# A change to a kernel

A Trainium2 kernel in raw Bass. Each change is traced through the code before it is run; then its result is given, and at the end why.

## The inputs

From the reference program:

~~~python
kernel_name = 'mk_decoder_preln_d1_seqx_r8_7b2801'
~~~

The reference program's inputs, by name, type and shape:

~~~text
x: float32 [128, 64, 128]
ctx_1024: float32 [128, 64, 128]
L0_attn_Wq: float32 [128, 128]
L0_attn_Wk: float32 [8, 128]
L0_attn_Wv: float32 [8, 128]
L0_xattn_Wi0: float32 [512, 256]
L0_xattn_Wh0: float32 [512, 128]
L0_xattn_bi0: float32 [512]
L0_xattn_bh0: float32 [512]
L0_xattn_Wi1: float32 [512, 128]
L0_xattn_Wh1: float32 [512, 128]
L0_xattn_bi1: float32 [512]
L0_xattn_bh1: float32 [512]
L0_xattn_Wq: float32 [128, 128]
L0_xattn_Wo: float32 [128, 256]
L0_xattn_bo: float32 [128]
L0_ffn_router_W: float32 [128, 8]
L0_ffn_router_b: float32 [8]
L0_ffn_W1: float32 [8, 128, 512]
L0_ffn_b1: float32 [8, 512]
L0_ffn_W2: float32 [8, 512, 128]
L0_ffn_b2: float32 [8, 128]
~~~

## The kernel

This version passes the check below. Parts that the changes do not touch are left out, as marked.

~~~python
from contextlib import ExitStack
import concourse.bass as bass
from concourse import mybir
F32 = mybir.dt.float32
F16 = mybir.dt.float16
BF16 = mybir.dt.bfloat16
I32 = mybir.dt.int32
U32 = mybir.dt.uint32
ALU = mybir.AluOpType
ACT = mybir.ActivationFunctionType
AX = mybir.AxisListType
P = 128
B, T, D = 128, 64, 128
NPAIR = B // 2
NH, DK = 16, 8
HG = 4
EPS = 1e-5
GB = B // 2
GP = GB // 2
NE, FF = 8, 512
FC = FF // P
WIDE = 512 // GP
# ... lines 23 to 26 left out
S = 4096.0
NT = B * T // P + NE
AT_X2, AT_GATE, AT_ROW, ROW = D, 2 * D, 2 * D + 1, 2 * D + 2
NOWHERE = 2 * B * T
REGION = B * T + P
NROWS = NE * REGION + NE * P
RING = 8
WX0, WA0, WH0, WI1, WH1 = 0, 4, 8, 12, 16
def wait(eng, semaphore, value):
    if not (isinstance(value, int) and value <= 0):
        eng.wait_ge(semaphore, value)
def decoder_kernel(nc, x, ctxT, wqT, wkT, wvT, wi0T, wh0T, bi0, bh0, wi1T, wh1T, bi1, bh1,
                   xwq, woT, bo, rw, rb, w1, b1, w2, b2, out):
    x1_dram = nc.dram_tensor("x1_scratch", [B, T, D], F32, kind="Internal").ap()
    xs_dram = nc.dram_tensor("sorted_x", [NROWS, ROW], F32, kind="Internal").ap()
    with ExitStack() as persist:
        block_sems = []
        def sem(name):
            block_sems.append(nc.alloc_semaphore(name=name))
            return block_sems[-1]
        def clear_semaphores():
# ... lines 48 to 52 left out
        ident = sbp("ident", [P, P])
# ... lines 54 to 57 left out
        XA = X[:, :].rearrange("p (t b) -> p t b", b=B)
# ... lines 59 to 64 left out
        KH = sbr("KH", [P, 2, B * T], F16)
        VH = sbr("VH", [P, 2, NPAIR, D], F16)
        XT = sbr("XT", [P, 2, B, T], F16)
        WL = sbr("WL", [P, 20, 2, P], F16)
# ... lines 69 to 71 left out
        II = sbr("II", [P, 64])
# ... lines 73 to 81 left out
        with ExitStack() as c1:
            def sb(name, shape, dt=F32):
                return c1.enter_context(nc.sbuf_tensor(name, shape, dt))
# ... lines 85 to 124 left out
            with nc.Block() as block:
                @block.sync
                def _(sync):
                    sync.dma_start(CT, ctxT).then_inc(s_ctx, 16)
                    sync.dma_start(xwq_sb[:, :], xwq).then_inc(s_wo, 16)
                    sync.dma_start(wo_sb[:, :, :], woT.rearrange("(a p) n -> p a n", a=2)).then_inc(s_wo, 16)
# ... lines 131 to 133 left out
                    sync.dma_start(bo_sb[:, :], bo.rearrange("(p a) -> p a", a=1)).then_inc(s_wo, 16)
# ... lines 135 to 137 left out
                def _(act):
# ... lines 139 to 148 left out
                    for blk in range(20):
                        col = (S0 if blk < 12 else S1) + (8 if blk % 4 == 2 else 0)
                        nc.scalar.activation(WL[:, blk, 0, :], wl32[:, blk * P:(blk + 1) * P], ACT.Copy,
                                             scale=sc[:, col:col + 1]).then_inc(a_w, 1)
# ... lines 153 to 163 left out
                def _(pool):
                    pool.memset(bb[:, :, :], 0.0).then_inc(s_bz, 1)
                    pool.memset(ident[:, :], 0.0).then_inc(s_const, 1)
# ... lines 167 to 181 left out
                def _(pe):
                    pe.wait_ge(s_const, 9)
                    pe.wait_ge(v_mx, 8)
                    nc.tensor.transpose(psS[0:8, 0:P], mx[:, :], ident[:, :]).then_inc(p_sc, 1)
# ... lines 186 to 188 left out
                    for c in range(16):
# ... lines 190 to 195 left out
                        for n in range(4):
                            mm = nc.tensor.matmul(psV[:, c % 2, n * P:(n + 1) * P],
                                                  CT[:, (4 * c + n) * P:(4 * c + n + 1) * P], wo_sb[:, 0, :],
                                                  start=True, stop=True)
                        mm.then_inc(p_v, 1)
                @block.vector
                def _(dve):
# ... lines 203 to 221 left out
                    nc.vector.tensor_scalar(dg[:, :], ident[0:8, 0:8], mxr[:, 0:1], None, ALU.mult).then_inc(v_sc, 1)
                    dve.wait_ge(p_sc, 2)
                    n = 2
                    def step(ins):
                        nonlocal n
                        n += 1
                        ins.then_inc(v_sc, 1)
                        dve.wait_ge(v_sc, n)
# ... lines 230 to 242 left out
                    nc.vector.tensor_reduce(pm[:, :], ident[:, :].rearrange("p (h k) -> p h k", h=2), AX.X,
                                            ALU.add).then_inc(v_pm, 1)
# ... lines 245 to 249 left out
                    nc.vector.tensor_reduce(par[:, 0:1], ident[0:64, 0:64:2], AX.X, ALU.add).then_inc(v_b, 1)
                    nc.vector.tensor_reduce(par[:, 1:2], ident[0:64, 1:64:2], AX.X, ALU.add).then_inc(v_b, 1)
# ... lines 252 to 274 left out
                    for blk in range(20):
                        col = (S0 if blk < 12 else S1) + (8 if blk % 4 == 2 else 0)
# ... lines 277 to 294 left out
        with ExitStack() as c2:
            def sb(name, shape, dt=F32):
                return c2.enter_context(nc.sbuf_tensor(name, shape, dt))
# ... lines 298 to 369 left out
            with nc.Block() as block:
                @block.tensor
                def _(pe):
                    pe.wait_ge(v_c, 5)
                    pe.wait_ge(v_w2, QA + 2)
                    def split3(out, w, x, first=0):
                        for k, (a, b) in enumerate(((0, 0), (1, 0), (0, 1))):
                            mm = nc.tensor.matmul(out, w(a), x(b), start=(k == 0), stop=(k == 2))
                        return mm
                    def scores(n, u):
                        for a in range(QA):
                            for b in range(2):
                                for g in range(4):
                                    mm = nc.tensor.matmul(
# ... lines 384 to 388 left out
                    def step(i, u):
                        if has(i + 2):
                            n = i + 2
                            pe.wait_ge(v_xn, n + 1)
                            wait(pe, v_qs, n)
                            wait(pe, v_vb, n - 1)
                            nc.tensor.transpose(psK[:, 0:P], xn[:, u, :], ident[:, :]).then_inc(p_xt, 1)
                        if has(i + 1):
                            n = i + 1
                            pe.wait_ge(v_qs, n + 1)
                            wait(pe, v_sub, n)
                            scores(n, 1 - u).then_inc(p_s, 1)
                        if has(i - 1):
                            n = i - 1
                            pe.wait_ge(a_o, n + 1)
                            wait(pe, v_y, 2 * n)
                            if has(i) and not has(i + 1):
                                pe.wait_ge(v_sub, i + 1)
                            for k in range(4):
                                c0 = 256 + k % 2 * P
                                mm = nc.tensor.transpose(psSc[:, k // 2, c0:c0 + P], pv[:, k * P:(k + 1) * P], ident[:, :])
                            mm.then_inc(p_ot, 1)
                        if has(i):
                            pe.wait_ge(a_ex, i + 1)
                            for hp in range(8):
                                mm = nc.tensor.transpose(psT[:, hp // 4, (hp % 4) * P:(hp % 4 + 1) * P],
                                                         pr[:, u, 2 * hp:2 * hp + 2, :].rearrange("p h k -> p (h k)"),
                                                         ident[:, :])
                                if hp % 4 == 3:
                                    mm.then_inc(p_pt, 1)
# ... lines 419 to 425 left out
                        if has(i + 1):
                            wait(pe, v_vb, i + 1)
                            for b in range(2):
                                for h in range(2):
                                    mm = split3(psK[64 * h:64 * h + 64, 2 * P + DK * b:2 * P + DK * (b + 1)],
                                                lambda k: xh[:, 1 - u, k, 64 * b:64 * b + 64], lambda k: wvs[:, k, :])
                            mm.then_inc(p_v, 1)
                        elif has(i + 2):
                            pe.sem_inc(p_v, 1)
                        if has(i):
                            pe.wait_ge(v_vb, i + 1)
                            for half in range(2):
                                pe.wait_ge(a_pt, 2 * i + half + 1)
                                for w, c0 in ((VB[:, u, :, :, :], 0), (ob[:, :, :, :], 256)):
                                    for j in range(4):
                                        mm = nc.tensor.matmul(psT[32 * j:32 * j + 32, 0, c0 + half * P:c0 + (half + 1) * P],
                                                              w.rearrange("p a b d -> p (a b d)"), prT[:, 4 * half + j, :],
                                                              start=True, stop=True)
                            mm.then_inc(p_o, 1)
                    run_steps(pe, step)
                @block.scalar
                def _(act):
# ... lines 448 to 455 left out
                    def step(i, u):
                        if has(i - 1):
                            n = i - 1
                            act.wait_ge(p_o, n + 1)
                            wait(act, p_ot, n)
                            nc.scalar.activation(pv[:, :], psT[:, 0, :], ACT.Copy).then_inc(a_o, 1)
                        if has(i + 2):
                            n = i + 2
                            act.wait_ge(p_xt, n + 1)
                            nc.scalar.activation(xh[:, u, 0, :], psK[:, 0:P], ACT.Copy, scale=S).then_inc(a_xh, 1)
                        if has(i):
                            wait(act, p_o, i)
                            for k in range(2):
                                act.wait_ge(p_pt, 2 * i + k + 1)
                                nc.scalar.activation(prT[:, 4 * k:4 * k + 4, :].rearrange("p n t -> p (n t)"),
                                                     psT[:, k, :], ACT.Copy).then_inc(a_pt, 1)
                        if has(i + 2):
                            n = i + 2
                            act.wait_ge(p_q, n + 1)
                            wait(act, v_qs, n)
                            nc.scalar.activation(hq[:, :], psQ[:, :], ACT.Copy, scale=lo[:, 0:1]).then_inc(a_hq, 1)
                            act.wait_ge(p_v, i + 3)
                            nc.scalar.activation(hk[:, :], psK[:, P:2 * P], ACT.Copy, scale=lo[:, 1:2]).then_inc(a_hq, 1)
                        if has(i + 1):
                            act.wait_ge(v_sub, i + 2)
                            pn = pr[:, 1 - u, :, :].rearrange("p h k -> p (h k)")
                            nc.scalar.activation(pn, pn, ACT.Exp, scale=s2[:, 3:4]).then_inc(a_ex, 1)
                    run_steps(act, step)
                @block.vector
                def _(dve):
                    nc.vector.tensor_copy(
                        wrep[:, 0:QA, :, :, :].rearrange("p a g r d -> p (a g) r d"),
                        wq_sb[:, :].rearrange("p (h d) -> p h d", d=DK).unsqueeze(2).broadcast_to([P, NH, 4, DK])).then_inc(v_c, 1)
                    nc.vector.tensor_copy(
                        wrep[:, QA, :, :, :].rearrange("p g r d -> p (g r) d"),
                        wk_sb[:, :].unsqueeze(1).broadcast_to([P, 16, DK])).then_inc(v_c, 1)
                    nc.vector.tensor_reduce(m4[:, :], ident[:, :].rearrange("p (g r d) -> p r g d", g=4, r=4),
                                            AX.XY, ALU.add).then_inc(v_c, 1)
                    for b in range(2):
                        nc.vector.tensor_copy(ob[:, b, :, :], pm[:, :].unsqueeze(2).broadcast_to([P, 2, DK])).then_inc(v_c, 1)
# ... lines 496 to 504 left out
                    nc.vector.tensor_tensor(lo[:, 0:1], m4[:, 2:3], m4[:, 3:4], ALU.add).then_inc(v_c, 1)
                    nc.vector.tensor_tensor(lo[:, 1:2], m4[:, 1:2], m4[:, 3:4], ALU.add).then_inc(v_c, 1)
# ... lines 507 to 514 left out
                    nc.vector.tensor_scalar(sd[:, :], mv[:, :, 1], EPS, None, ALU.add).then_inc(v_st, 1)
# ... lines 516 to 528 left out
                    def step(i, u):
# ... lines 530 to 534 left out
                        if has(i + 3):
                            n = i + 3
                            wait(dve, p_xt, n - 1)
                            wait(dve, v_x1, i - 1)
                            nc.vector.tensor_scalar(xn[:, 1 - u, :], X[:, bass.ds(n * D, D)], mvf[:, bass.ds(n * 2, 1)],
                                                    rs[:, bass.ds(n, 1)], ALU.subtract, ALU.mult).then_inc(v_xn, 1)
                        if has(i - 2):
                            if not has(i + 3):
                                dve.wait_ge(v_x1, i - 1)
                            nc.vector.bn_stats(x1_stf[:, bass.ds((i - 2) * 6, 6)],
                                               X[:, bass.ds((i - 2) * D, D)]).then_inc(v_x1st, 1)
# ... lines 546 to 570 left out
                        if has(i + 1):
                            n = i + 1
                            dve.wait_ge(v_m, n + 1)
                            wait(dve, p_pt, 2 * (n - 1))
# ... lines 575 to 584 left out
                        if has(i + 1):
                            n = i + 1
                            dve.wait_ge(p_v, n + 2)
                            wait(dve, p_o, n - 1)
# ... lines 589 to 593 left out
                        if has(i - 1):
# ... lines 595 to 597 left out
                            nc.vector.tensor_tensor(xrow, xrow, yv[:, :, :].rearrange("p (g a) d -> p a g d", g=4),
                                                    ALU.add).then_inc(v_x1, 1)
# ... lines 600 to 603 left out
        with ExitStack() as c3:
            def sb(name, shape, dt=F32):
                return c3.enter_context(nc.sbuf_tensor(name, shape, dt))
# ... lines 607 to 610 left out
            psX = c3.enter_context(nc.psum_tensor("psX", [P, 2, 512], F32))
# ... lines 612 to 621 left out
            with nc.Block() as block:
# ... lines 623 to 627 left out
                def _(pe):
                    for c in range(NC4):
                        if c >= 2:
                            pe.wait_ge(v_xt, c - 1)
                        for n in range(4):
                            pe.wait_ge(v_xn, 4 * c + n + 1)
                            mm = nc.tensor.transpose(psX[:, c % 2, n * P:(n + 1) * P], xn[:, (4 * c + n) % 8, :], ident[:, :])
                        mm.then_inc(p_xt, 1)
# ... lines 636 to 646 left out
                def _(dve):
# ... lines 648 to 650 left out
                    nc.vector.tensor_scalar(sd[:, :], mv[:, :, 1], EPS, None, ALU.add).then_inc(v_st3z, 1)
# ... lines 652 to 668 left out
        with ExitStack() as c4:
            def sb(name, shape, dt=F32):
                return c4.enter_context(nc.sbuf_tensor(name, shape, dt))
# ... lines 672 to 674 left out
            for g in range(2):
# ... lines 676 to 696 left out
                ps = lambda n: c4.enter_context(nc.psum_tensor(f"{n}_{t}", [P, 512], F32))
# ... lines 698 to 738 left out
            with nc.Block() as block:
                @block.tensor
                def _(pe):
                    pe.wait_ge(s_zero, 18)
                    def gates(q, layer, blk, mov, parts=((0, 0), (1, 0), (0, 1))):
                        for j in range(4):
                            for w, m in parts:
                                mm = nc.tensor.matmul(q.z[layer][:, j * GB:(j + 1) * GB], WL[:, blk + j, w, :],
                                                      mov[m], start=False, stop=False, skip_group_check=True)
                        return mm
                    def gates_as_ready(q, layer, blk, mov, ready, t):
                        wait(pe, ready, 2 * t - 1)
                        gates(q, layer, blk, mov, ((0, 0), (1, 0)))
                        wait(pe, ready, 2 * t)
                        return gates(q, layer, blk, mov, ((0, 1),))
                    def bias(q, layer):
# ... lines 755 to 768 left out
                    def half(L, A, lt, at):
                        last = isinstance(at, int) and at == T - 1
                        def scores(n0, n1):
                            for n in range(n0, n1):
                                pair = A.g * GP + n
                                for k in range(2):
                                    mm = nc.tensor.matmul(A.S[:, WIDE * n:WIDE * n + streamed(n)],
# ... lines 776 to 784 left out
                        if A:
# ... lines 786 to 789 left out
                            for k in range(2):
                                mm = nc.tensor.matmul(A.S[0:64, 0:64], A.sm[:, :, k], II[:, :],
                                                      start=(k == 0), stop=(k == 1))
                            mm.then_inc(A.s_st, 1)
# ... lines 794 to 798 left out
                        if A:
                            pe.wait_ge(A.s_pe, at + 1)
                            nc.tensor.transpose(A.S[:, 128:256], A.pe[:, :], ident[:, :]).then_inc(A.s_pt, 1)
                            if not last:
                                early0x(A, at + 1)
                        if A:
# ... lines 805 to 809 left out
                            for n in range(GP):
                                pair = A.g * GP + n
                                for k in range(2):
                                    mm = nc.tensor.matmul(A.M[:, WIDE * n:WIDE * (n + 1)], VH[:, k, pair, :],
                                                          A.pm[:, 2 * n:2 * n + WIDE // 2, :].rearrange("p b k -> p (b k)"),
                                                          start=False, stop=False, skip_group_check=True)
                            mm.then_inc(A.s_mx, 1)
# ... lines 817 to 822 left out
                def _(act):
                    def half(L, A, lt, at):
# ... lines 825 to 828 left out
                        def out_gate(l):
                            act.wait_ge(L.s_tg[l], lt + 1)
                            nc.scalar.activation(L.os[l][:, :], L.gt[l][:, 3, :], ACT.Copy, scale=S / 2,
                                                 bias=S / 2).then_inc(L.s_os[l], 1)
# ... lines 833 to 847 left out
                        if A:
                            act.wait_ge(A.s_ar, at + 1)
                            wait(act, A.s_ao, at)
# ... lines 851 to 854 left out
                def _(pool):
# ... lines 856 to 866 left out
                    def half(L, A, lt, at):
# ... lines 868 to 871 left out
                        if A:
                            pool.wait_ge(A.s_ta, at + 1)
                            pool.tensor_copy(X[:, bass.ds(at * B + A.g * GB, GB)], A.a32[:, :]).then_inc(A.s_ao, 1)
# ... lines 875 to 887 left out
                def _(dve):
                    dve.wait_ge(s_zero, 18)
                    def half(L, A, lt, at):
                        def cell(l):
                            dve.wait_ge(L.s_tg[l], lt + 1)
                            nc.vector.scalar_tensor_tensor(L.u[l][:, 0, :], L.gt[l][:, 1, :], 1.0, L.c[l][:, :],
                                                           ALU.add, ALU.mult).then_inc(L.s_uv[l], 1)
                            nc.vector.scalar_tensor_tensor(L.u[l][:, 1, :], L.gt[l][:, 0, :], 1.0, L.gt[l][:, 2, :],
                                                           ALU.add, ALU.mult).then_inc(L.s_uv[l], 1)
                            dve.wait_ge(L.s_uv[l], 2 * lt + 2)
                            nc.vector.scalar_tensor_tensor(L.c[l][:, :], L.u[l][:, 0, :], 0.5, L.u[l][:, 1, :],
                                                           ALU.mult, ALU.add).then_inc(L.s_c[l], 1)
                        def hidden(l):
                            dve.wait_ge(L.s_tc[l], lt + 1)
                            dve.wait_ge(L.s_os[l], lt + 1)
                            nc.vector.tensor_tensor(L.h[l][:, 0:GB, 0], L.os[l][:, :], L.tc[l][:, :],
                                                    ALU.mult).then_inc(L.s_h[l], 1)
                            nc.vector.tensor_tensor(L.h32[l][:, :], L.os[l][:, :], L.tc[l][:, :],
                                                    ALU.mult).then_inc(L.s_h32[l], 1)
# ... lines 907 to 928 left out
                        if A:
                            dve.wait_ge(A.s_r, at + 1)
                            nc.vector.scalar_tensor_tensor(
                                A.pe[0:64, :].rearrange("p (h s) -> p h s", h=2),
                                A.p[:, :].unsqueeze(1).broadcast_to([64, 2, 64]), A.r[:, 0:1], pmask[:, :, :],
# ... lines 934 to 941 left out
                        if L:
                            hidden(1)
                            hidden_low(1)
                        if A:
                            dve.wait_ge(A.s_mx, at + 1)
                            nc.vector.tensor_reduce(A.ar[:, :].rearrange("p (n b) -> p n b", b=2), A.Mv,
                                                    AX.X, ALU.add).then_inc(A.s_ar, 1)
# ... lines 949 to 957 left out
        with ExitStack() as c5:
            def sb(name, shape, dt=F32):
                return c5.enter_context(nc.sbuf_tensor(name, shape, dt))
# ... lines 961 to 963 left out
            TG = T // NG
            CG = TG // 4
            TOK = sb("TOK", [P, T, ROW])
            XN = TOK[:, :, 0:D]
# ... lines 968 to 974 stand in the diff
            wgt = sb("wgt", [P, NE])
            upper = sb("upper", [P, P])
            st6 = sb("st6c", [P, T, 6])
            mv = sb("mvc", [P, T, 2])
            sd = sb("sdc", [P, T])
            rs = sb("rsc", [P, T])
# ... lines 981 to 992 left out
            cnti = sb("cnti", [P, NE], I32)
            unit = sb("unit", [P, NE])
            end = sb("end", [P, NE])
            slotf = sb("slotf", [P, T])
            slot = sb("slot", [P, T], U32)
            tilestart = sb("tilestart", [P, NT])
# ... lines 999 to 1005 stand in the diff
            v_zt = sem("v_zt")
# ... lines 1007 to 1013 stand in the diff
            ys = sb("ys", [P, 4, D])
            psX = ps("psX5", [P, 2, 512])
            psH = ps("psH", [P, 2, 512])
            psHT = ps("psHT", [P, 2, 512])
# ... lines 1018 to 1020 left out
            s_wf = sem("s_wf")
# ... lines 1022 to 1039 left out
            v_c = sem("v_c5")
            d_sc = sem("d_sc")
            v_tab = sem("v_tab")
            v_gate = sem("v_gate")
            d_x = [sem(f"d_x{u}") for u in range(RING)]
# ... lines 1045 to 1052 stand in the diff
            v_yb = sem("v_yb")
            g_go = sem("g_go")
            d_ys = [sem(f"d_ys{u}") for u in range(4)]
            NCH = T // 4
            out_rows = out.rearrange("b t d -> (b t) d")
            def run_tiles(eng, step):
                head = RING + 6
                for j in range(head):
                    step(j, j % RING)
                body = (NT - 2 - head) // RING * RING
                with eng.Fori(head, head + body - RING + 1, RING) as j:
                    for k in range(RING):
                        step(j + k, (head + k) % RING)
                for j in range(head + body, NT + 1):
                    step(j, j % RING)
            def tile(j):
                return not isinstance(j, int) or 0 <= j < NT
            with nc.Block() as block:
                @block.sync
                def _(sync):
                    for g in range(NG):
                        sync.dma_start(X2[:, TG * g:TG * (g + 1), :], x1_dram[:, TG * g:TG * (g + 1), :]).then_inc(s_x2[g], 16)
                    sync.dma_start(rw_sb[:, :], rw).then_inc(s_rw, 16)
                    sync.dma_start(rbb[:, :], rb.rearrange("(a n) -> a n", a=1).broadcast_to([P, NE])).then_inc(s_rw, 16)
# ... lines 1077 to 1083 stand in the diff
                        wait(sync, d_ys[u % 4], 4 * (j - u % 4) - 16)
                        sync.dma_start(xr[:, u, :], xs_dram[bass.ds(row, P), :]).then_inc(d_x[u], 16)
                    sync.wait_ge(v_zt, 2)
                    for e in range(NE):
                        sync.dma_start(xs_dram[NE * REGION + e * P:NE * REGION + (e + 1) * P, :], zt[:, :]).then_inc(d_z, 16)
                    sync.wait_ge(v_last, 1)
                    for e in range(NE):
                        row = sync.value_load(lasti[0:1, e:e + 1], min_val=0, max_val=NROWS - P)
                        sync.dma_start(xs_dram[bass.ds(row, P), :], zt[:, :]).then_inc(d_z, 16)
                    sync.wait_ge(v_tab, 1)
                    sync.wait_ge(d_z, 16 * 2 * NE)
                    sync.wait_ge(d_sc, 16 * T)
                    def step(j, u):
                        if tile(j):
                            load(j, u)
                    run_tiles(sync, step)
                    for u in range(4):
                        sync.wait_ge(d_ys[u], 4 * NT)
                @block.gpsimd
                def _(pool):
                    pool.memset(zt[:, :], 0.0).then_inc(v_zt, 1)
                    pool.wait_ge(v_zt, 1)
                    pool.memset(zt[:, AT_ROW:].bitcast(I32), NOWHERE).then_inc(v_zt, 1)
# ... lines 1107 to 1110 left out
                    pool.iota(TOK[:, :, AT_ROW:].bitcast(I32), pattern=[[1, T], [0, 1]], base=0,
                              channel_multiplier=T).then_inc(g_c, 1)
                    pool.wait_ge(g_c, 3)
                    for t in range(T):
                        pool.wait_ge(v_slot, t // TG + 1)
                        pool.wait_ge(v_gate, t // TG + 1)
                        pool.indirect_dma_start(xs_dram, bass.IndirectOffsetOnAxis(slot[:, t:t + 1], 0),
                                                TOK[:, t, :], None).then_inc(d_sc, 16)
                    last_row = pool.to_reg(B * T - 1)
                    def store(j, u):
                        pool.wait_ge(v_ys, j + 1)
                        pool.sem_inc(g_go, 1)
                        pool.indirect_dma_start(out_rows, bass.IndirectOffsetOnAxis(
                            xr[:, u, AT_ROW:].bitcast(U32), 0), ys[:, u % 4, :], None,
                            bounds_check=last_row, oob_is_err=False).then_inc(d_ys[u % 4], 16)
                    def step(j, u):
                        if tile(j):
                            store(j, u)
                    run_tiles(pool, step)
                @block.tensor
                def _(pe):
                    def turn_back(g):
                        for c in range(CG * g, CG * (g + 1)):
                            if c >= 2:
                                pe.wait_ge(v_x2, c - 1)
                            for n in range(4):
                                mm = nc.tensor.transpose(psHT[:, c % 2, n * P:(n + 1) * P], XA[:, 4 * c + n, :], ident[:, :])
                            mm.then_inc(p_a, 1)
                    def logits(c):
                        pe.wait_ge(a_t, c + 1)
                        for n in range(4):
                            t = 4 * (c % CG) + n
                            mm = nc.tensor.matmul(psH[:, c // CG % 2, t * NE:(t + 1) * NE], xT[:, c % 2, n * P:(n + 1) * P],
                                                  rw_sb[:, :], start=True, stop=True)
                        mm.then_inc(p_l, 1)
                    def group_logits(g):
                        for c in range(CG * g, CG * (g + 1)):
                            if c >= 2:
                                pe.wait_ge(a_t, c - 1)
                            for n in range(4):
                                pe.wait_ge(v_xn, 4 * c + n + 1)
                                mm = nc.tensor.transpose(psX[:, c % 2, n * P:(n + 1) * P], XN[:, 4 * c + n, :], ident[:, :])
                            mm.then_inc(p_t, 1)
# ... lines 1154 to 1168 left out
                            turn_back(g + 2)
                        ranks(g)
                    def turn(j, u):
                        pe.wait_ge(d_x[u], 2 * (j - u) + 16)
                        wait(pe, a_xt, j - 1)
                        nc.tensor.transpose(psX[:, u % 2, 0:P], xr[:, u, 0:D], ident[:, :]).then_inc(p_xt, 1)
                    def first_column(j):
# ... lines 1176 to 1192 stand in the diff
                                                  start=(c == 0), stop=(c == FC - 1))
                        mm.then_inc(p_y, 1)
                    pe.wait_ge(v_tab, 1)
                    pe.wait_ge(s_wf, 64)
                    turn(0, 0)
                    hidden(0, 0, first_column(0))
                    turn(1, 1)
                    def step(j, u8):
                        u = u8 % 2
                        if tile(j + 1):
                            next_col = first_column(j + 1)
                        if tile(j - 1):
# ... lines 1205 to 1212 stand in the diff
                            output(j - 1, 1 - u, before_col)
                    run_tiles(pe, step)
                @block.scalar
                def _(act):
                    for g in range(NG):
                        act.wait_ge(v_sd, g + 1)
                        gs = slice(TG * g, TG * (g + 1))
# ... lines 1220 to 1225 left out
                            if c >= 2:
                                act.wait_ge(p_l, c - 1)
                            nc.scalar.activation(xT[:, c % 2, :], psX[:, c % 2, :], ACT.Copy).then_inc(a_t, 1)
                    act.wait_ge(v_sub, NG)
# ... lines 1230 to 1250 stand in the diff
                    for e in range(NE):
                        dve.memset(wgt[:, e:e + 1], float(NE - e)).then_inc(v_c, 1)
                        dve.memset(first[:, e:e + 1], float(e * REGION)).then_inc(v_c, 1)
                        dve.memset(base[:, e:e + 1], float(e * REGION)).then_inc(v_c, 1)
                        dve.memset(keep[:, e, 0:1], 0.0).then_inc(v_c, 1)
                        dve.memset(keep[:, e, 1:], 1.0).then_inc(v_c, 1)
                    dve.memset(tilestart[:, :], float(P)).then_inc(v_c, 1)
                    dve.memset(unit[:, :], 1.0).then_inc(v_c, 1)
                    def add_a(g):
                        dve.wait_ge(s_x2[g], 16)
                        for c in range(CG * g, CG * (g + 1)):
                            dve.wait_ge(p_a, c + 1)
                            xc = X2[:, 4 * c:4 * c + 4, :]
                            nc.vector.tensor_tensor(xc, psHT[:, c % 2, :].rearrange("p (t d) -> p t d", d=D), xc,
                                                    ALU.add).then_inc(v_x2, 1)
                    k = 0
                    def step(ins):
                        nonlocal k
                        k += 1
                        ins.then_inc(v_r, 1)
                        dve.wait_ge(v_r, k)
                    def statistics(g):
# ... lines 1273 to 1280 left out
                        nc.vector.tensor_scalar(sd[:, gs], mv[:, gs, 1], EPS, None, ALU.add).then_inc(v_sd, 1)
# ... lines 1282 to 1290 left out
                    def choose(g):
# ... lines 1292 to 1297 left out
                        step(nc.vector.tensor_tensor(one[:, :, :], lg[:, :, :], m1[:, :].unsqueeze(2).broadcast_to(full), ALU.is_equal))
                        step(nc.vector.tensor_tensor(one[:, :, :], one[:, :, :], wgt[:, :].unsqueeze(1).broadcast_to(full), ALU.mult))
                        step(nc.vector.tensor_reduce(m1[:, :], one[:, :, :], AX.X, ALU.max))
                        nc.vector.tensor_tensor(one[:, :, :], one[:, :, :], m1[:, :].unsqueeze(2).broadcast_to(full),
                                                ALU.is_equal).then_inc(v_one, 1)
                    def place(g):
# ... lines 1304 to 1308 left out
                        step(nc.vector.tensor_tensor(tot[:, :, 0], tot[:, :, 0], base[:, :], ALU.add))
                        step(nc.vector.tensor_tensor_scan(cum[:, :, :].rearrange("p e t -> p (e t)"),
                                                          keep[:, :, :].rearrange("p e t -> p (e t)"),
                                                          tot[:, :, :].rearrange("p e t -> p (e t)"), 0.0, ALU.mult, ALU.add))
                        step(nc.vector.tensor_copy(base[:, :], cum[:, :, TG - 1]))
                        step(nc.vector.tensor_tensor(sl[:, :, :], cum[:, :, :].rearrange("p e t -> p t e"), psN, ALU.subtract))
                        step(nc.vector.tensor_tensor(sl[:, :, :], psU, sl[:, :, :], ALU.add))
                        step(nc.vector.tensor_tensor(sl[:, :, :], sl[:, :, :], one[:, :, :], ALU.mult))
                        step(nc.vector.tensor_reduce(slotf[:, gs], sl[:, :, :], AX.X, ALU.add))
                        nc.vector.tensor_copy(slot[:, gs], slotf[:, gs]).then_inc(v_slot, 1)
                        dve.wait_ge(a_eg, g + 1)
                        step(nc.vector.tensor_reduce(m1[:, :], eg[:, :, :], AX.X, ALU.add))
                        nc.vector.reciprocal(TOK[:, gs, AT_GATE], m1[:, :]).then_inc(v_gate, 1)
                    def tables():
                        nc.vector.tensor_copy(lasti[:, :], base[:, :]).then_inc(v_last, 1)
                        step(nc.vector.tensor_tensor(cnt[:, :], base[:, :], first[:, :], ALU.subtract))
                        step(nc.vector.tensor_scalar(cnt[:, :], cnt[:, :], float(P - 1), None, ALU.add))
# ... lines 1326 to 1328 left out
                        step(nc.vector.tensor_tensor_scan(end[:, :], unit[:, :], cnt[:, :], 0.0, ALU.mult, ALU.add))
                        step(nc.vector.tensor_scalar(cnt[:, :], cnt[:, :], -1.0, float(REGION), ALU.mult, ALU.add))
                        step(nc.vector.tensor_tensor_scan(tilestart[:, :], ones[:, 0:NT], tilestart[:, :], -float(P),
                                                          ALU.mult, ALU.add))
                        step(nc.vector.tensor_tensor(past[:, :, :], tilestart[:, :].unsqueeze(2).broadcast_to([P, NT, NE]),
                                                     end[:, :].unsqueeze(1).broadcast_to([P, NT, NE]), ALU.is_ge))
                        step(nc.vector.tensor_reduce(tex[:, :], past[:, :, :], AX.X, ALU.add))
# ... lines 1336 to 1341 stand in the diff
                        nc.vector.tensor_tensor(rtab[:, :], rowf[:, :], tilestart[:, :], ALU.add).then_inc(v_tab, 1)
                    add_a(0)
                    statistics(0)
                    add_a(1)
                    normalise(0)
                    dve.wait_ge(s_rw, 32)
                    dve.wait_ge(v_c, 5 * NE + 2)
                    for g in range(NG):
                        if g + 1 < NG:
                            statistics(g + 1)
                        if g + 2 < NG:
                            add_a(g + 2)
                        choose(g)
                        if g + 1 < NG:
                            normalise(g + 1)
# ... lines 1357 to 1367 stand in the diff
                        nc.vector.tensor_tensor(yb[:, u % 2, :], psY[:, u % 2, 0:P], b2_sb[:, bass.ds(col, D)], ALU.add).then_inc(v_yb, 1)
                    def finish(j, u):
                        dve.wait_ge(v_yb, j + 1)
                        dve.wait_ge(d_x[u], 2 * (j - u) + 16)
                        wait(dve, d_ys[u % 4], 4 * (j - u % 4))
# ... lines 1373 to 1383 stand in the diff
                    run_tiles(dve, tile_step)
def kernel(**inputs):
    import numpy as np
    import concourse.bacc as bacc
    from concourse.bass_utils import run_bass_kernel_spmd
# ... lines 1389 to 1391 left out
    arrays = {
        "x": g["x"], "ctxT": c(ctx.transpose(2, 0, 1).reshape(D, B * T)),
        "wqT": c(g["L0_attn_Wq"].T), "wkT": c(g["L0_attn_Wk"].T), "wvT": c(g["L0_attn_Wv"].T),
        "wi0T": c(g["L0_xattn_Wi0"].T), "wh0T": c(g["L0_xattn_Wh0"].T),
        "bi0": g["L0_xattn_bi0"], "bh0": g["L0_xattn_bh0"],
        "wi1T": c(g["L0_xattn_Wi1"].T), "wh1T": c(g["L0_xattn_Wh1"].T),
        "bi1": g["L0_xattn_bi1"], "bh1": g["L0_xattn_bh1"],
        "xwq": g["L0_xattn_Wq"], "woT": c(g["L0_xattn_Wo"].T), "bo": g["L0_xattn_bo"],
        "rw": g["L0_ffn_router_W"], "rb": g["L0_ffn_router_b"],
        "w1": g["L0_ffn_W1"], "b1": g["L0_ffn_b1"],
        "w2": g["L0_ffn_W2"], "b2": g["L0_ffn_b2"],
    }
    nc = bacc.Bacc("TRN2", target_bir_lowering=False, num_devices=1)
    aps = {}
    feed = {}
    for name, a in arrays.items():
        a = c(a)
        feed[f"in_{name}"] = a
        aps[name] = nc.dram_tensor(f"in_{name}", a.shape, mybir.dt.from_np(a.dtype), kind="ExternalInput").ap()
    o = nc.dram_tensor("out_0", [B, T, D], F32, kind="ExternalOutput").ap()
# ... lines 1412 to 1414 left out
~~~

## The check

Each version is built for the chip and then run in the instruction-level simulator with its race detector on. The run must end, and the outputs must be finite and agree with the reference within bounds. A version can fail by a data race, a semaphore race, a deadlock, NaN or inf, wrong values, a read of memory that it has not written, or a refusal by the build. The simulator fills memory that was never written with NaN and refuses most reads of bytes that still belong to an earlier tile. The race detector takes semaphore waits and drains, with what follows from them, as order. Queue order serves between TensorE's matmuls and transposes, except in the row-tile case below; on another engine it does not order a compute instruction's write after an earlier compute instruction's read, whatever the distance. It also counts as data races, when nothing orders them, two engines on one PSUM bank and 32-partition quadrant, reads included; two matmuls from different row tiles of one tiling mode into one bank and quadrant; and two Pool instructions in which different Q7 cores both read or both write the same 16 partitions, the cores being counted from each operand's start partition. A wait on an engine's compute instruction covers its earlier compute instructions. Most reads of SBUF or PSUM bytes last written under another tensor's name are refused, padding included.

## Change 1, to the kernel above

~~~diff
--- before.py
+++ after.py
@@ -968,7 +968,7 @@
             X2 = TOK[:, :, AT_X2:AT_GATE]
             w1_sb = sb("w1_sb", [P, NE * FF])
             w2_sb = sb("w2_sb", [P, NE * FC * D])
-            b1_sb = sb("b1_sb", [P, NE * FF])
+            b1_sb = sb("b1_sb", [P, NE * FC])
             b2_sb = sb("b2_sb", [P, NE * D])
             rw_sb = sb("rw_sb", [P, NE])
             rbb = sb("rbb", [P, NE])
@@ -999,7 +999,7 @@
             past = sb("past", [P, NT, NE])
             tex = sb("tex", [P, NT])
             rowf = sb("rowf", [P, NT])
-            etab = sb("etab", [P, 2, NT], I32)
+            etab = sb("etab", [P, 3, NT], I32)
             rtab = sb("rtab", [P, NT], I32)
             zt = sb("zt", [P, ROW])
             lasti = sb("lasti", [P, NE], I32)
@@ -1007,7 +1007,6 @@
             v_last = sem("v_last")
             d_z = sem("d_z")
             xgT = sb("xgT", [P, 2, P])
-            hb = sb("hb", [P, 2, FF])
             hT = sb("hT", [P, 2, FC, P])
             xr = sb("xr", [P, RING, ROW])
             yb = sb("yb", [P, 2, D])
@@ -1045,8 +1044,7 @@
             p_xt = sem("p_xt5")
             a_xt = sem("a_xt5")
             p_h = sem("p_h")
-            v_hb = sem("v_hb")
-            p_ht = sem("p_ht")
+            v_ht = sem("v_ht")
             a_ht = sem("a_ht")
             p_y = sem("p_y")
             v_ys = sem("v_ys")
@@ -1077,7 +1075,7 @@
                     sync.dma_start(w1_sb[:, :].rearrange("p (e f) -> p e f", e=NE), w1.rearrange("e p f -> p e f")).then_inc(s_wf, 16)
                     sync.dma_start(w2_sb[:, :].rearrange("p (e c n) -> p e c n", e=NE, c=FC),
                                    w2.rearrange("e (c p) n -> p e c n", p=P)).then_inc(s_wf, 16)
-                    sync.dma_start(b1_sb[:, :], b1.rearrange("(a e) f -> a (e f)", a=1).broadcast_to([P, NE * FF])).then_inc(s_wf, 16)
+                    sync.dma_start(b1_sb[:, :], b1.rearrange("e (c p) -> p (e c)", p=P)).then_inc(s_wf, 16)
                     sync.dma_start(b2_sb[:, :], b2.rearrange("(a e) f -> a (e f)", a=1).broadcast_to([P, NE * D])).then_inc(s_wf, 16)
                     def load(j, u):
                         row = sync.value_load(rtab[0:1, bass.ds(j, 1)], min_val=0, max_val=NROWS - P)
@@ -1176,17 +1174,14 @@
                         return pe.value_load(etab[0:1, 0, bass.ds(j, 1)], min_val=0, max_val=(NE - 1) * FF)
                     def hidden(j, u, col):
                         pe.wait_ge(a_xt, j + 1)
-                        wait(pe, v_hb, j - 1)
-                        nc.tensor.matmul(psH[:, u, :], xgT[:, u, :], w1_sb[:, bass.ds(col, FF)],
-                                         start=True, stop=True).then_inc(p_h, 1)
-                    def turn_hidden(j, u):
-                        pe.wait_ge(v_hb, j + 1)
-                        wait(pe, a_ht, j - 1)
+                        wait(pe, a_ht, 2 * (j - 1))
+                        wait(pe, v_ht, 2 * (j - 1))
                         for c in range(FC):
-                            mm = nc.tensor.transpose(psHT[:, u, c * P:(c + 1) * P], hb[:, u, c * P:(c + 1) * P], ident[:, :])
-                        mm.then_inc(p_ht, 1)
+                            nc.tensor.matmul(psH[:, u, c * P:(c + 1) * P], w1_sb[:, bass.ds(col + c * P, P)], xgT[:, u, :],
+                                             start=True, stop=True).then_inc(p_h, 1)
                     def output(j, u, col):
-                        pe.wait_ge(a_ht, j + 1)
+                        pe.wait_ge(a_ht, 2 * j + 2)
+                        pe.wait_ge(v_ht, 2 * j + 2)
                         wait(pe, v_yb, j - 1)
                         for c in range(FC):
                             mm = nc.tensor.matmul(psY[:, u, 0:P], hT[:, u, c, :], w2_sb[:, bass.ds(col + c * P, P)],
@@ -1205,8 +1200,6 @@
                             before_col = first_column(j - 1)
                         if tile(j + 2):
                             turn(j + 2, (u8 + 2) % RING)
-                        if tile(j):
-                            turn_hidden(j, u)
                         if tile(j + 1):
                             hidden(j + 1, 1 - u, next_col)
                         if tile(j - 1):
@@ -1230,21 +1223,24 @@
                     nc.scalar.activation(eg[:, :, :], eg[:, :, :], ACT.Exp).then_inc(a_eg, 1)
                     def turned(j, u):
                         act.wait_ge(p_xt, j + 1)
-                        wait(act, p_h, j - 1)
+                        wait(act, p_h, 4 * (j - 1))
                         nc.scalar.activation(xgT[:, u, :], psX[:, u, 0:P], ACT.Copy).then_inc(a_xt, 1)
                     def relu(j, u):
-                        act.wait_ge(p_ht, j + 1)
+                        col = act.value_load(etab[0:1, 2, bass.ds(j, 1)], min_val=0, max_val=(NE - 1) * FC)
                         wait(act, p_y, j - 1)
-                        nc.scalar.activation(hT[:, u, :, :].rearrange("p c n -> p (c n)"), psHT[:, u, :],
-                                             ACT.Relu).then_inc(a_ht, 1)
+                        for c in (0, 2):
+                            act.wait_ge(p_h, 4 * j + c + 1)
+                            nc.scalar.activation(hT[:, u, c, :], psH[:, u, c * P:(c + 1) * P], ACT.Relu,
+                                                 bias=b1_sb[:, bass.ds(col + c, 1)]).then_inc(a_ht, 1)
                     turned(0, 0)
                     turned(1, 1)
+                    relu(0, 0)
                     def step(j, u8):
                         u = u8 % 2
                         if tile(j + 2):
                             turned(j + 2, u)
-                        if tile(j):
-                            relu(j, u)
+                        if tile(j + 1):
+                            relu(j + 1, 1 - u)
                     run_tiles(act, step)
                 @block.vector
                 def _(dve):
@@ -1336,6 +1332,7 @@
                         step(nc.vector.tensor_scalar(tex[:, :], tex[:, :], float(NE - 1), None, ALU.min))
                         step(nc.vector.tensor_scalar(etab[:, 0, :], tex[:, :], float(FF), None, ALU.mult))
                         step(nc.vector.tensor_scalar(etab[:, 1, :], tex[:, :], float(D), None, ALU.mult))
+                        step(nc.vector.tensor_scalar(etab[:, 2, :], tex[:, :], float(FC), None, ALU.mult))
                         step(nc.vector.tensor_tensor(past[:, :, :], past[:, :, :],
                                                      cnt[:, :].unsqueeze(1).broadcast_to([P, NT, NE]), ALU.mult))
                         step(nc.vector.tensor_reduce(rowf[:, :], past[:, :, :], AX.X, ALU.add))
@@ -1357,11 +1354,13 @@
                         place(g)
                     tables()
                     dve.wait_ge(v_tab, 1)
-                    def add_b1(j, u):
-                        col = dve.value_load(etab[0:1, 0, bass.ds(j, 1)], min_val=0, max_val=(NE - 1) * FF)
-                        dve.wait_ge(p_h, j + 1)
-                        wait(dve, p_ht, j - 1)
-                        nc.vector.tensor_tensor(hb[:, u, :], psH[:, u, :], b1_sb[:, bass.ds(col, FF)], ALU.add).then_inc(v_hb, 1)
+                    def relu(j, u):
+                        col = dve.value_load(etab[0:1, 2, bass.ds(j, 1)], min_val=0, max_val=(NE - 1) * FC)
+                        wait(dve, p_y, j - 1)
+                        for c in (1, 3):
+                            dve.wait_ge(p_h, 4 * j + c + 1)
+                            nc.vector.tensor_scalar(hT[:, u, c, :], psH[:, u, c * P:(c + 1) * P],
+                                                    b1_sb[:, bass.ds(col + c, 1)], 0.0, ALU.add, ALU.max).then_inc(v_ht, 1)
                     def add_b2(j, u):
                         col = dve.value_load(etab[0:1, 1, bass.ds(j, 1)], min_val=0, max_val=(NE - 1) * D)
                         dve.wait_ge(p_y, j + 1)
@@ -1373,11 +1372,11 @@
                         nc.vector.scalar_tensor_tensor(ys[:, u % 4, :], yb[:, u % 2, :], xr[:, u, AT_GATE:AT_GATE + 1],
                                                        xr[:, u, AT_X2:AT_GATE], ALU.mult, ALU.add).then_inc(v_ys, 1)
                     dve.wait_ge(s_wf, 64)
-                    add_b1(0, 0)
+                    relu(0, 0)
                     def tile_step(j, u8):
                         u = u8 % 2
                         if tile(j + 1):
-                            add_b1(j + 1, 1 - u)
+                            relu(j + 1, 1 - u)
                         if tile(j - 1):
                             add_b2(j - 1, 1 - u)
                             finish(j - 1, (u8 + RING - 1) % RING)
~~~

### Trace

1. The diff, in order.
- `b1_sb` shrinks from [P, 4096] to [P, NE*FC] = [P, 32].
- `etab` gains a third plane.
- `hb` is removed. Semaphores `v_hb` and `p_ht` go and `v_ht` comes.
- The `b1` load becomes `b1.rearrange("e (c p) -> p (e c)", p=P)`.
- PE: `hidden` issues four matmuls into `psH[:, u, c*P:(c+1)*P]`, each incrementing `p_h`. `turn_hidden` is removed. `output` waits on `a_ht` and `v_ht`.
- ACT: `turned` waits `4 * (j - 1)`. `relu` handles chunks 0 and 2 with a bias column, and `relu(0, 0)` is added before the loop.
- DVE: `etab[:, 2, :]` is computed. `add_b1` becomes `relu` for chunks 1 and 3.

2. Layout of the bias. Does column `col + c` hold the right values? `b1` is [8, 512] and f = c*128 + p. Partition p, column e*4 + c holds b1[e, c*128 + p]. The table gives `tex * FC` = 4e, with a maximum of 28, which is the `max_val`; 28 + 3 = 31 lies inside 32 columns. The DRAM side steps 128 floats in its last dim, so it lowers to one descriptor per element. That is 32 × 128 = 4096 data descriptors over 16 engines, 256 each, far under 65,535. It is slow but well formed; whether the builder objects to a strided last dim is not shown. `s_wf` still receives four increments of 16, so 64 stands.

3. Algebra. The matmul computes lhsT.T @ rhs. With lhsT = `w1_sb[:, col + c*P ...]` (d × f) and rhs = `xgT[:, u, :]` (d × token), the result is f × token. That is exactly what `hT[:, u, c, :]` held after the old transposes. The bias is now per partition: ACT computes relu(1·in + bias), and DVE computes (in + b1) max 0. The values agree with the old path. One PSUM input on DVE plus a pointer scalar in SBUF is allowed, and the output is SBUF.

4. Who orders the `etab` and `b1_sb` reads on ACT? ACT has no printed `v_tab` wait. `relu(0, 0)` follows `turned(0, 0)` on ACT, which waits `p_xt >= 1`. PE increments `p_xt` in `turn(0, 0)` after `pe.wait_ge(v_tab, 1)` and `pe.wait_ge(s_wf, 64)`. The last instruction of `tables` carries `v_tab`, and the plane-2 write is a `step` waited on before it. Both tables are therefore covered by what follows from the waits.

5. Counts. Tile 0: PE raises `p_h` to 1, 2, 3, 4; ACT waits 1 and 3, DVE waits 2 and 4. Tile 1 covers 5 to 8. `turned(2)` waits `p_h >= 4`, so tile 0's readers of `xgT[:, 0]` are done. `hidden(2)` waits `a_ht >= 2` and `v_ht >= 2`, so both engines have left tile 0's `psH[:, 0]`. `output(0)` waits 2 and 2. `relu(2)` waits `p_y >= 1`, so `output(0)` has read `hT[:, 0]`. In the middle, j = 20: `hidden(20)` waits 38 on each, which is tiles 0 to 18. At the last tile, NT = 8192/128 + 8 = 72, j = 71: `p_h` ends at 288, and the DVE wait for c = 3 is 4·71 + 4 = 288. These agree.

6. Is there a cycle? PE step 0 runs turn(2), hidden(1), and no output. ACT step 0 runs turned(2), needing `p_xt` 3 and `p_h` 4, then relu(1). PE turn(2) needs `a_xt` 2 (or less), given by turned(1, 1) before the loop. Step 1: turn(3), hidden(2) after relu(0) on both engines, then output(0). ACT's relu(2) in step 1 waits for output(0), whose inputs relu(0) are already issued earlier. DVE's relu(2) likewise precedes add_b2(0), which waits only on `p_y`. In the steady state output(j-1) needs nothing that stands behind it, and nothing waits on the removed `v_hb` or `p_ht` in the printed lines.

7. Now the bank itself. `psH` is [P, 2, 512] F32, so `psH[:, u, :]` is 2048 bytes: exactly one bank, over all four quadrants. All four chunks c = 0..3 of a tile lie in that bank. Does ACT's read start only once PE has finished with the bank? For tile 0, c = 0, ACT waits `act.wait_ge(p_h, 4 * j + c + 1)`, that is `p_h >= 1`. That is met when the first of the four matmuls completes. PE has no wait between the four matmuls: the loop simply issues c = 1, 2, 3 into `psH[:, 0, 128:512]`. So ACT's read of `psH[:, 0, 0:128]` is unordered with the matmul writes for c = 1, 2, 3. The columns are disjoint, but the Trainium skill's PSUM page states that two engines on one bank and quadrant collide even at different addresses, and the check counts that as a data race.

8. Does some other wait separate them? ACT's other wait in `relu` is `wait(act, p_y, j - 1)`, skipped for j = 0. Its previous `turned(1, 1)` wait is on `p_xt >= 2`; PE issues `turn(1, 1)` after `hidden(0, 0, ...)`, so `p_xt >= 2` is reached after all four matmuls of tile 0. A wait on an engine's compute instruction covers its earlier compute instructions, so tile 0's PE-against-ACT pair is ordered after all. For ACT the charge in step 7 must be corrected for tile 0. For tile 1, `relu(1, 1)` follows `turned(2, 0)`, which waits `p_xt >= 3`; `turn(2)` precedes `hidden(1)` in step 0. Hence the c = 0 read of `psH[:, 1, 0:128]` needs only `p_h >= 5`, while matmuls 6, 7, 8 write the same bank. The collision stands at tile 1.

9. DVE for tile 0: `relu(0, 0)` waits `p_h >= 2` and reads `psH[:, 0, 128:256]`, while matmuls c = 2, 3 write bank 0. DVE has no `p_xt` wait to save it, so this pair is already unordered at tile 0.

10. ACT against DVE: both read `psH[:, u]` of the same tile. ACT's chunk 2 needs `p_h >= 4j + 3` and DVE's chunk 1 needs `p_h >= 4j + 2`. No wait on `v_ht` stands in ACT's `relu`, nor on `a_ht` in DVE's. The two reads of one bank are unordered, and reads are counted too.

11. `hT` itself is clean: ACT writes c = 0, 2, DVE writes c = 1, 3, and `output` waits on both. `psHT` is now used only by `turn_back` and `add_a`, well before.

12. Weighing: values, counts and table ordering hold. The unordered accesses to one `psH` bank, first DVE against PE at tile 0, together with ACT against DVE, exist on every schedule because no semaphore separates them. A builder objection to the strided `b1` load is only a small possibility. The forecast is a data race in the form of a PSUM bank conflict.

Verdict before the run: it fails with a data race (chance of passing: 4 in 100).

### Result

The version was refused by the build.

~~~text
ValueError: Your last dimension for in_b1 ap.ap=[[1, 128], [128, 32]] isn't contiguous! This results in O(n) DMAs for 1 element each. Fix or silence with `dma_start(..., allow_slow_non_contiguous=True)` or `with nc.allow_non_contiguous_dma(reason=...)`, which add [1, 1] padding
  line 1411, in kernel: decoder_kernel(nc, out=o, **aps)
  line 1069, in decoder_kernel: @block.sync
  line 1078, in _: sync.dma_start(b1_sb[:, :], b1.rearrange("e (c p) -> p (e c)", p=P)).then_inc(s_wf, 16)
~~~

## Trying a fix

The message names `in_b1` with pattern [[1, 128], [128, 32]]: partitions step one float, and the 32 columns step 128, so every element is its own run. The new line `b1.rearrange("e (c p) -> p (e c)", p=P)` sets it off; step 2 left this open. A repair can load contiguous rows and turn them on chip: `b1r` takes 32 rows of 128, PE transposes it, and DVE copies it to `b1_sb`. Silencing the refusal would only hide the scattered transfer.

Behind it stand the `psH` conflicts of steps 8 to 10: PE writes, ACT and DVE share one bank. `psHT` is free in the tile loop, so the odd chunks move there. Each reader then waits for the last matmul into its own bank, `p_h` 4j+3 or 4j+4.

~~~diff
--- before.py
+++ after.py
@@ -970,4 +970,5 @@
             w2_sb = sb("w2_sb", [P, NE * FC * D])
             b1_sb = sb("b1_sb", [P, NE * FC])
+            b1r = sb("b1r", [NE * FC, P])
             b2_sb = sb("b2_sb", [P, NE * D])
             rw_sb = sb("rw_sb", [P, NE])
@@ -1046,4 +1047,6 @@
             p_h = sem("p_h")
             v_ht = sem("v_ht")
+            p_b1t = sem("p_b1t")
+            v_b1t = sem("v_b1t")
             a_ht = sem("a_ht")
             p_y = sem("p_y")
@@ -1076,5 +1079,5 @@
                     sync.dma_start(w2_sb[:, :].rearrange("p (e c n) -> p e c n", e=NE, c=FC),
                                    w2.rearrange("e (c p) n -> p e c n", p=P)).then_inc(s_wf, 16)
-                    sync.dma_start(b1_sb[:, :], b1.rearrange("e (c p) -> p (e c)", p=P)).then_inc(s_wf, 16)
+                    sync.dma_start(b1r[:, :], b1.rearrange("e (c p) -> (e c) p", p=P)).then_inc(s_wf, 16)
                     sync.dma_start(b2_sb[:, :], b2.rearrange("(a e) f -> a (e f)", a=1).broadcast_to([P, NE * D])).then_inc(s_wf, 16)
                     def load(j, u):
@@ -1178,5 +1181,5 @@
                         wait(pe, v_ht, 2 * (j - 1))
                         for c in range(FC):
-                            nc.tensor.matmul(psH[:, u, c * P:(c + 1) * P], w1_sb[:, bass.ds(col + c * P, P)], xgT[:, u, :],
+                            nc.tensor.matmul((psH, psHT)[c % 2][:, u, c * P:(c + 1) * P], w1_sb[:, bass.ds(col + c * P, P)], xgT[:, u, :],
                                              start=True, stop=True).then_inc(p_h, 1)
                     def output(j, u, col):
@@ -1190,4 +1193,5 @@
                     pe.wait_ge(v_tab, 1)
                     pe.wait_ge(s_wf, 64)
+                    nc.tensor.transpose(psY[:, 0, 0:NE * FC], b1r[:, :], ident[0:NE * FC, 0:NE * FC]).then_inc(p_b1t, 1)
                     turn(0, 0)
                     hidden(0, 0, first_column(0))
@@ -1230,9 +1234,10 @@
                         wait(act, p_y, j - 1)
                         for c in (0, 2):
-                            act.wait_ge(p_h, 4 * j + c + 1)
+                            act.wait_ge(p_h, 4 * j + 3)
                             nc.scalar.activation(hT[:, u, c, :], psH[:, u, c * P:(c + 1) * P], ACT.Relu,
                                                  bias=b1_sb[:, bass.ds(col + c, 1)]).then_inc(a_ht, 1)
                     turned(0, 0)
                     turned(1, 1)
+                    act.wait_ge(v_b1t, 1)
                     relu(0, 0)
                     def step(j, u8):
@@ -1359,6 +1364,6 @@
                         wait(dve, p_y, j - 1)
                         for c in (1, 3):
-                            dve.wait_ge(p_h, 4 * j + c + 1)
-                            nc.vector.tensor_scalar(hT[:, u, c, :], psH[:, u, c * P:(c + 1) * P],
+                            dve.wait_ge(p_h, 4 * j + 4)
+                            nc.vector.tensor_scalar(hT[:, u, c, :], psHT[:, u, c * P:(c + 1) * P],
                                                     b1_sb[:, bass.ds(col + c, 1)], 0.0, ALU.add, ALU.max).then_inc(v_ht, 1)
                     def add_b2(j, u):
@@ -1373,4 +1378,7 @@
                                                        xr[:, u, AT_X2:AT_GATE], ALU.mult, ALU.add).then_inc(v_ys, 1)
                     dve.wait_ge(s_wf, 64)
+                    dve.wait_ge(p_b1t, 1)
+                    nc.vector.tensor_copy(b1_sb[:, :], psY[:, 0, 0:NE * FC]).then_inc(v_b1t, 1)
+                    dve.wait_ge(v_b1t, 1)
                     relu(0, 0)
                     def tile_step(j, u8):
~~~

Rows of 128 floats satisfy the refused rule, and `s_wf` still ends at 64. `p_b1t` and `v_b1t` order transpose, copy and both readers; `output(0)` reuses `psY` only after `v_ht` 2, behind the copy. Separate banks and the later `p_h` waits close the races. Space shrinks overall. Remaining risks are a left-out early use of `psY`, likely finished before `v_tab`, and ACT's register-held bias column. They are modest. Chance of passing: 80 in 100.

The patched version was refused by the build.

~~~text
AssertionError: a register-held lhsT / LDWEIGHTS address is not supported with float32 operands
  line 1419, in kernel: decoder_kernel(nc, out=o, **aps)
  line 1131, in decoder_kernel: @block.tensor
  line 1197, in _: hidden(0, 0, first_column(0))
  line 1183, in hidden: nc.tensor.matmul((psH, psHT)[c % 2][:, u, c * P:(c + 1) * P], w1_sb[:, bass.ds(col + c * P, P)], xgT[:, u, :],
~~~

### A second try, on top of the first

The first fault is gone: the build now passes the `b1r` load and stops at another fault that it hid. The message, at `hidden(0, 0, first_column(0))`, refuses a register-held lhsT with float32 operands. The change swapped the operands: `w1_sb[:, bass.ds(col + c * P, P)]` became stationary, and `col` comes from `pe.value_load`. As moving operand it had been legal, and `w2_sb` still is.

The repair must give each tile's weights a fixed address while keeping the swap. Sync already loads each tile's rows by register, so it also fetches the expert's 128 rows of `w1` into one of four slots; `etab` plane 1, `tex * D`, is that row. `d_w` orders load before matmuls, and `p_h` at 4(j-3) orders reuse. The whole-table load goes, so `s_wf` ends at 48.

~~~diff
--- before.py
+++ after.py
@@ -967,5 +967,5 @@
             XN = TOK[:, :, 0:D]
             X2 = TOK[:, :, AT_X2:AT_GATE]
-            w1_sb = sb("w1_sb", [P, NE * FF])
+            w1_sb = sb("w1_sb", [P, 4, FF])
             w2_sb = sb("w2_sb", [P, NE * FC * D])
             b1_sb = sb("b1_sb", [P, NE * FC])
@@ -1049,4 +1049,5 @@
             p_b1t = sem("p_b1t")
             v_b1t = sem("v_b1t")
+            d_w = [sem(f"d_w{u}") for u in range(4)]
             a_ht = sem("a_ht")
             p_y = sem("p_y")
@@ -1076,5 +1077,4 @@
                     sync.dma_start(rw_sb[:, :], rw).then_inc(s_rw, 16)
                     sync.dma_start(rbb[:, :], rb.rearrange("(a n) -> a n", a=1).broadcast_to([P, NE])).then_inc(s_rw, 16)
-                    sync.dma_start(w1_sb[:, :].rearrange("p (e f) -> p e f", e=NE), w1.rearrange("e p f -> p e f")).then_inc(s_wf, 16)
                     sync.dma_start(w2_sb[:, :].rearrange("p (e c n) -> p e c n", e=NE, c=FC),
                                    w2.rearrange("e (c p) n -> p e c n", p=P)).then_inc(s_wf, 16)
@@ -1085,4 +1085,7 @@
                         wait(sync, d_ys[u % 4], 4 * (j - u % 4) - 16)
                         sync.dma_start(xr[:, u, :], xs_dram[bass.ds(row, P), :]).then_inc(d_x[u], 16)
+                        wrow = sync.value_load(etab[0:1, 1, bass.ds(j, 1)], min_val=0, max_val=(NE - 1) * D)
+                        wait(sync, p_h, 4 * (j - 3))
+                        sync.dma_start(w1_sb[:, u % 4, :], w1.rearrange("e p f -> (e p) f")[bass.ds(wrow, P), :]).then_inc(d_w[u % 4], 16)
                     sync.wait_ge(v_zt, 2)
                     for e in range(NE):
@@ -1176,10 +1179,11 @@
                     def first_column(j):
                         return pe.value_load(etab[0:1, 0, bass.ds(j, 1)], min_val=0, max_val=(NE - 1) * FF)
-                    def hidden(j, u, col):
+                    def hidden(j, u, s):
+                        pe.wait_ge(d_w[s], 4 * (j - s) + 16)
                         pe.wait_ge(a_xt, j + 1)
                         wait(pe, a_ht, 2 * (j - 1))
                         wait(pe, v_ht, 2 * (j - 1))
                         for c in range(FC):
-                            nc.tensor.matmul((psH, psHT)[c % 2][:, u, c * P:(c + 1) * P], w1_sb[:, bass.ds(col + c * P, P)], xgT[:, u, :],
+                            nc.tensor.matmul((psH, psHT)[c % 2][:, u, c * P:(c + 1) * P], w1_sb[:, s, c * P:(c + 1) * P], xgT[:, u, :],
                                              start=True, stop=True).then_inc(p_h, 1)
                     def output(j, u, col):
@@ -1192,13 +1196,11 @@
                         mm.then_inc(p_y, 1)
                     pe.wait_ge(v_tab, 1)
-                    pe.wait_ge(s_wf, 64)
+                    pe.wait_ge(s_wf, 48)
                     nc.tensor.transpose(psY[:, 0, 0:NE * FC], b1r[:, :], ident[0:NE * FC, 0:NE * FC]).then_inc(p_b1t, 1)
                     turn(0, 0)
-                    hidden(0, 0, first_column(0))
+                    hidden(0, 0, 0)
                     turn(1, 1)
                     def step(j, u8):
                         u = u8 % 2
-                        if tile(j + 1):
-                            next_col = first_column(j + 1)
                         if tile(j - 1):
                             before_col = first_column(j - 1)
@@ -1206,5 +1208,5 @@
                             turn(j + 2, (u8 + 2) % RING)
                         if tile(j + 1):
-                            hidden(j + 1, 1 - u, next_col)
+                            hidden(j + 1, 1 - u, (u8 + 1) % 4)
                         if tile(j - 1):
                             output(j - 1, 1 - u, before_col)
@@ -1377,5 +1379,5 @@
                         nc.vector.scalar_tensor_tensor(ys[:, u % 4, :], yb[:, u % 2, :], xr[:, u, AT_GATE:AT_GATE + 1],
                                                        xr[:, u, AT_X2:AT_GATE], ALU.mult, ALU.add).then_inc(v_ys, 1)
-                    dve.wait_ge(s_wf, 64)
+                    dve.wait_ge(s_wf, 48)
                     dve.wait_ge(p_b1t, 1)
                     nc.vector.tensor_copy(b1_sb[:, :], psY[:, 0, 0:NE * FC]).then_inc(v_b1t, 1)
~~~

Every stationary operand now has a fixed address, so the refusal should go. Slot s holds tiles s, s+4 and so on, and `d_w[s]` reaches 4(j-s)+16 at tile j. The load of tile j waits only for `hidden(j - 4)`, whose inputs are issued earlier, so no cycle arises. Space falls by 8 KiB per partition. The remaining risks are a left-out `s_wf` wait and ACT's register-held bias column, neither yet exercised. Chance of passing: 77 in 100.

The patched version passed the check.

The run confirms that both build refusals are cured; the patched version, not run on a chip, tested the bank split only together with the rest. The try's "waits only for `hidden(j - 4)`" is not exact: the `w1` load also follows the `d_ys` wait in `load`, which asks for the store of tile j - 8 and closes no cycle. The fears about `psY` and `s_wf` concerned left-out lines, for which only the pass speaks. Given up are the resident `w1` table, some prefetch and chunk-by-chunk reading behind PE.

## Why change 1 failed

The builder decides both cases. In raw Bass, a DMA whose last dimension has a step larger than 1 is refused unless the call or a `with` block around it allows otherwise, and a float32 stationary operand needs a fixed address. The old `b1` load kept f last, with step 1, behind a broadcast. The old matmul had `xgT[:, u, :]` as lhsT, with the `w1_sb` slice moving.

The Trainium skill's DMA page gives the first rule's cost: a strided last dim lowers to one descriptor per element and should be rearranged. The refusal itself comes from the builder.

On a chip. The build refuses this version, so no program exists and nothing reaches a chip.

The trace in hindsight. Step 2 had the first fault in hand: "it lowers to one descriptor per element". It called the load well formed, compared 256 descriptors per engine with the 65,535 limit and left the builder's answer open. Step 12 then ranked a refusal below a race, though a build error comes before any run.

Step 3 checked the algebra of the swapped operands, but no step asked whether a register-offset `w1_sb` slice may be stationary. The build of the first try answered that with float32 operands it may not.

Step 7's charge against ACT is false for tile 0, as step 8 finds. With that correction the race argument of steps 7 to 10 agrees with the printed waits at tiles 0 and 1 and with the stated bank rule, but no run showed it. The patched version separates the engines: even chunks in `psH` for ACT, odd ones in `psHT` for DVE, each read after the last matmul into its bank.

Step 6 leaves one count loose: it says "2 (or less)" where `turn(2)` waits `a_xt` 1; its conclusion is not affected.

To carry over. When a change to a raw Bass kernel rewrites a DMA's access pattern, work out the step of its last dimension; if it is greater than 1 and neither the call nor a block around it carries an allowance, forecast a build refusal ahead of any fault that needs a run. When it changes a matmul's stationary operand, by a swap or otherwise, check also that a float32 one has no register-held address.
